# A change to a kernel

A Trainium2 kernel in raw Bass. Each change is traced through the code before it is run; then its result is given, and at the end why.

## The kernel

This version passes the check below. Parts that the changes do not touch are left out, as marked.

~~~python
from contextlib import ExitStack
import concourse.bass as bass
from concourse import mybir
F32 = mybir.dt.float32
BF16 = mybir.dt.bfloat16
ALU = mybir.AluOpType
ACT = mybir.ActivationFunctionType
AX_X = mybir.AxisListType.X
P = 128
B, S, D = 4, 512, 128
TPB = S // P
NT = B * TPB
NTOK = B * S
# ... lines 14 to 16 left out
E0, E1 = 8, 8
HID = 512
NH, DK = 16, 8
QG = NH // 4
PIECES = 6
KR = PIECES * DK
KM = KR + 3
HALF = 64
NBLK = NT + E1 - 1
VW = DK + 1
ATT_SCALE = float(DK) ** -0.5
DENSE = B * E0
# ... lines 29 to 35 stand in the diff
SPREADS = 4
ROW = D + 4
PACKS = {
# ... lines 39 to 50 left out
def offsets(fields):
    out, at = {}, 0
    for name, width in fields:
        out[name] = (at, at + width)
        at += width
    return out, at
def adaln_kernel(nc, x_in, mod_in, mixw_in, moe0_in, attn_in, moe1_in, const_in, bconst_in, kones_in, out):
    with ExitStack() as ctx:
# ... lines 59 to 61 left out
        def sem(name):
            if name not in sems:
                sems[name] = ctx.enter_context(nc.semaphore(name))
            return sems[name]
        ps = ctx.enter_context(nc.psum_tensor("ps", [P, 8, 512], F32))
        w = {}
        packed = {}
# ... lines 69 to 79 left out
        ident, identb = w["ident"], w["identb"]
        x = sb("x", [P, NT, D])
        rows = sb("rows", [P, NT, ROW])
        xn = rows[:, :, 0:D]
        hT = sb("hT", [P, NTOK])
        siluc = sb("siluc", [P, 8])
        modT = sb("modT", [P, 6, 2, B])
# ... lines 87 to 97 left out
        ARENA = 31328
        KAUG = ARENA - NH // 2 * S
        VA = KAUG - 2 * TPB * NH * 32
        arena = sb("arena", [P, ARENA])
        class Area:
            def __init__(self, room, size):
                self.room, self.size, self.at = room, size, 0
            def take(self, n, dt=F32):
                words = n if dt == F32 else n // 2
                v = self.room[:, self.at:self.at + words]
                self.at += words
                assert self.at <= self.size, self.at
                return v if dt == F32 else v.bitcast(dt)
        ar = Area(arena, ARENA)
# ... lines 112 to 140 left out
        ar = Area(arena, ARENA)
        off, total = offsets(PACKS["moe1"])
        packed["moe1"] = ar.take(total)
        for name, (lo, hi) in off.items():
            w[name] = packed["moe1"][:, lo:hi]
        later = ar.at
# ... lines 147 to 168 stand in the diff
        mres = ar.take(16).rearrange("p (q j) -> p q j", q=4)
        mpc = ar.take(2 * 48, BF16).rearrange("p (k q j i) -> p k q j i", k=2, q=4, j=4)
        mT = ar.take(2 * S, BF16).rearrange("p (k t) -> p k t", k=2)
        used = Area(packed["mod"], offsets(PACKS["mod"])[1])
        ot = used.take(S)
        rden = ar.take(16).rearrange("p (q j) -> p q j", q=4)
# ... lines 175 to 180 stand in the diff
        xb = ar.take(NBLK * ROW).rearrange("p (j d) -> p j d", d=ROW)
        xT = ar.take(2 * P).rearrange("p (k s) -> p k s", k=2)
        gs = ar.take(2 * HID).rearrange("p (k h) -> p k h", k=2)
        w1 = ar.take(2 * HID).rearrange("p (k h) -> p k h", k=2)
# ... lines 185 to 202 left out
        RING = 3
# ... lines 204 to 213 left out
        ring = []
        units, at_slot, maxima_done = [], [], [0]
# ... lines 216 to 222 left out
            return [bj for bj, at_it in ROPE_AT.items() if at_it == it and i == (1 if bj[1] == 2 else 5)]
        def parts_at(it):
# ... lines 225 to 234 stand in the diff
                        ring.append((("mx", it + 2, n), ("mx", 16 * (it + 2) + maxima_done[n + 1])))
                if i == 2 and 0 <= it + 1 < 16:
                    ring.append((("mT", it + 1), ("mT", it + 2)))
                if i == 3 and 0 <= it - 1:
                    ring.append((("oT", it - 1), ("at", it)))
                if i == 5 and it >= 4 and it % 4 == 0:
                    ring.append((("aT", it // 4 - 1), ("aT", it // 4)))
                if i == 7 and it >= 4 and it % 4 == 0:
                    ring.append((("ao", it // 4 - 1), ("x3", it // 4)))
                for b, j in ropes_at(it, i):
# ... lines 245 to 254 stand in the diff
                if ((0, 0, 0, 1, 1, 2), (0, 1, 2, 0, 1, 0))[a][c] == i:
                    queue.dma_start(qkd[b, a, :, :, c].rearrange("r h d t -> (r h) d t"), pc[:, a, i, :])\
                        .then_inc(sem(f"parts_out{a}" if b < 2 else "parts_late"), 16)
        def relayout(queue, name, b, r):
            for a in range(2):
                if r.start == 0 and b < 2:
                    queue.wait_ge(sem(f"parts_out{a}"), 16 * PIECES * (b + 1))
                elif r.start == 0:
                    queue.wait_ge(sem("parts_late"), 2 * 16 * PIECES * (b - 1))
                aug = (qaug, kaug)[a]
                for hh in range(2):
                    queue.dma_start(aug[HALF * hh:HALF * hh + KR, b % 2, r, :],
                                    qkd[b, a, r, hh].rearrange("r c d t -> (c d) r t")).then_inc(sem(name), 16)
        @block.sync
        def _(sp):
            sp.dma_start(x[:, :, :], x_in).then_inc(sem("ld_x"), 16)
            sp.dma_start(packed["mod"][:, :], mod_in).then_inc(sem("ld_mod"), 16)
            sp.dma_start(packed["const"][:, :], const_in).then_inc(sem("ld_const"), 16)
            sp.dma_start(packed["mixw"][:, :], mixw_in).then_inc(sem("ld_mixw"), 16)
            sp.dma_start(bconst[:, :], bconst_in).then_inc(sem("ld_bconst"), 16)
            sp.dma_start(packed["moe0"][:, :], moe0_in).then_inc(sem("ld_moe0"), 16)
            sp.dma_start(packed["attn"][:, :], attn_in).then_inc(sem("ld_attn"), 16)
            sp.wait_ge(sem("pool_const"), 3)
# ... lines 278 to 284 stand in the diff
            for i in range(DENSE):
                n, e = divmod(i, E0)
                if i >= SPREADS:
                    sp.wait_ge(sem("xm"), i - SPREADS + 1)
# ... lines 289 to 304 stand in the diff
                if g == 0 and b >= 2:
                    sp.wait_ge(sem("pv"), 4 * QG * (b - 1))
                for j in range(4):
# ... lines 308 to 313 stand in the diff
                sp.dma_start(xb[:, js, :], slots[:, js, :]).then_inc(sem(f"ld_moe1_{c}"), 16)
            sp.wait_ge(sem("returned"), 16 * NBLK)
            for b in range(B):
                sp.dma_start(yt[:, TPB * b:TPB * (b + 1), :], tokens_y[1 + b * S:1 + (b + 1) * S, :]
                             .rearrange("(t p) d -> p t d", p=P)).then_inc(sem(f"ld_moe1_{b}"), 16)
            for b in (1, 0, 2, 3):
# ... lines 320 to 323 left out
                ts = slice(TPB * b, TPB * (b + 1))
                sp.dma_start(out[:, ts, :], x[:, ts, :]).then_inc(sem("stored"), 16)
            sp.wait_ge(sem("stored"), 16 * B)
        def ln_stats(v, k, src, b):
            for t in range(TPB * b, TPB * (b + 1)):
                v.bn_stats(st[:, k, t, :], src[:, t, :]).then_inc(sem("ln_stats"), 1)
        def ln_moments(v, k, b):
            v.wait_ge(sem("ln_stats"), NT * k + TPB * (b + 1))
            for t in range(TPB * b, TPB * (b + 1)):
                v.bn_aggr(mv[:, k, t, :], st[:, k, t, :]).then_inc(sem("ln_moments"), 1)
        def ln_rstd(pool, k, b):
            ts = slice(TPB * b, TPB * (b + 1))
            pool.wait_ge(sem("ln_moments"), NT * k + TPB * (b + 1))
            if k == 0:
                pool.tensor_scalar(nmean[:, ts], mv[:, k, ts, 0], -1.0, None, ALU.mult)
            pool.tensor_scalar(rs[:, k, ts], mv[:, k, ts, 1], EPS, None, ALU.add).then_inc(sem("ln_var"), 1)
            pool.wait_ge(sem("ln_var"), B * k + b + 1)
            pool.tensor_tensor(rs[:, k, ts], rs[:, k, ts], neghalf[:, ts], ALU.pow).then_inc(sem("ln_rstd"), 1)
        def ln_apply(v, k, src, dst, b):
            v.wait_ge(sem("ln_rstd"), B * k + b + 1)
            for t in range(TPB * b, TPB * (b + 1)):
                v.tensor_scalar(dst[:, t, :], src[:, t, :], mv[:, k, t, 0:1], rs[:, k, t:t + 1],
                                ALU.subtract, ALU.mult).then_inc(sem("ln_out"), 1)
        def combine(engine, b, weighted, done, n):
            ts = slice(TPB * b, TPB * (b + 1))
# ... lines 349 to 353 left out
        def _(pool):
# ... lines 355 to 365 left out
            for i in range(NT + 3):
# ... lines 367 to 375 left out
                    pool.tensor_tensor(Dx[:, k], x3, w["D"].unsqueeze(2).to_broadcast([P, HEADS, HP]),
                                       ALU.mult).then_inc(sem("Dx"), 1)
# ... lines 378 to 391 left out
                if 0 <= i - 3:
                    t = i - 3
                    pool.wait_ge(sem("o_gated"), t + 1)
# ... lines 395 to 404 stand in the diff
                else:
                    pool.wait_ge(sem("yacc"), i)
                pool.tensor_tensor(yacc[:, ts], yacc[:, ts], pr[:, i % 2, :], ALU.add).then_inc(sem("yacc"), 1)
# ... lines 408 to 413 left out
                elif i == 11:
                    pool.wait_ge(sem("ld_attn"), 16)
# ... lines 416 to 446 stand in the diff
                pool.tensor_copy(mpc[:, k, :, :, 0], mx[:, k]).then_inc(sem("m_parts"), 1)
                pool.wait_ge(sem("m_parts"), 4 * s + 1)
                pool.tensor_tensor(mres[:, :, :], mx[:, k], mpc[:, k, :, :, 0], ALU.subtract).then_inc(sem("m_parts"), 1)
                pool.wait_ge(sem("m_parts"), 4 * s + 2)
                pool.tensor_copy(mpc[:, k, :, :, 1], mres[:, :, :]).then_inc(sem("m_parts"), 1)
                pool.wait_ge(sem("m_parts"), 4 * s + 3)
                pool.tensor_tensor(mpc[:, k, :, :, 2], mres[:, :, :], mpc[:, k, :, :, 1], ALU.subtract)\
                    .then_inc(sem("m_parts"), 1)
            def router_input(b, step):
                ts = slice(TPB * b, TPB * (b + 1))
# ... lines 457 to 460 left out
                    pool.wait_ge(sem("ln_out"), NT * 3 + TPB * (b + 3))
# ... lines 462 to 469 left out
            def late_relayout(b, g):
                pool.wait_ge(sem("pv"), 4 * (QG * (b - 2) + g + 1))
# ... lines 472 to 482 stand in the diff
                    b, a = parts_at(it)
                    rest(2 * b + a)
                    parts_out(pool, b, a, 0)
# ... lines 486 to 507 left out
                pool.wait_ge(sem("pr"), DENSE + j + 1)
# ... lines 509 to 515 left out
        def _(act):
# ... lines 517 to 519 left out
                act.wait_ge(sem("ln_rstd"), b + 1)
# ... lines 521 to 534 left out
            def mixer_in(b):
                act.wait_ge(sem("xnT_ps"), b + 1)
                act.activation(hT[:, b * S:(b + 1) * S], ps[:, 6 + b % 2, :], ACT.Identity,
                               scale=w["norm_w"], bias=w["norm_b"]).then_inc(sem("hT"), 1)
            mixer_in(0)
            mixer_in(1)
            def to_tokens(b):
                for c in range(3):
# ... lines 543 to 545 left out
                    ts = slice(TPB * b, TPB * (b + 1))
# ... lines 547 to 583 left out
            def hT_evac(k, layer, scale, bias, bank=6, sequences=range(B)):
                for b in sequences:
                    act.wait_ge(sem("xnT_ps"), B * (k - 1) + b + 1)
                    act.activation(hT[:, b * S:(b + 1) * S], ps[:, bank + b % 2, :], ACT.Identity,
                                   scale=modT[:, scale, layer, b:b + 1], bias=modT[:, bias, layer, b:b + 1])\
                        .then_inc(sem("hT"), 1)
# ... lines 590 to 628 left out
                    act.wait_ge(sem("sg"), j - 1)
                act.activation(gT[:, j % 2, :], ps[:, 2 + j % 2, :], ACT.Silu).then_inc(sem("sh"), 1)
            def shared_done(n):
                act.wait_ge(sem("z_acc"), 2 * (n + 1))
                act.activation(yacc[:, n * S:(n + 1) * S], ps[:, Z_BANK[n], :], ACT.Identity).then_inc(sem("z_sb"), 1)
# ... lines 634 to 640 left out
            for j in range(3, 8):
                shared_silu(j)
# ... lines 643 to 661 stand in the diff
                    act.wait_ge(sem("parts_late"), 2 * 16 * PIECES)
                elif b >= 1:
                    act.wait_ge(sem(f"parts_out{a}"), 16 * PIECES * b)
                act.activation(pc[:, a, 0, :], qk[:, a, :], ACT.Identity).then_inc(sem("part_hi"), 1)
            def part_mid(b, a):
                act.wait_ge(sem("res"), 2 * b + a + 1)
                act.activation(pc[:, a, 1, :], qk[:, a, :], ACT.Identity).then_inc(sem("part_mid"), 1)
            def probs(u):
# ... lines 670 to 675 left out
                act.activation(pt[:, u % 4, :, 0:n], ps[:, 4 + 2 * k:6 + 2 * k, 0:n], ACT.Exp,
                               scale=ATT_SCALE).then_inc(sem("probs"), 1)
            def values(b):
                k = ring_read(act, "va", b)
                act.wait_ge(sem("va_clear"), 2 * TPB + 1)
                if b >= 2:
# ... lines 682 to 702 stand in the diff
                        s = it - 1
                        act.wait_ge(sem("pv"), 4 * (s + 1))
                        if s >= 1:
                            act.wait_ge(sem("at"), s)
                        act.activation(ot[:, :], ps[:, 3, :], ACT.Identity).then_inc(sem("ot"), 1)
# ... lines 708 to 714 left out
                    if i == 5 and it >= 4 and it % 4 == 0:
                        k = ring_read(act, "aT", it // 4 - 1)
                        act.activation(aT[:, :], ps[:, k, :], ACT.Identity).then_inc(sem("aT"), 1)
                    if parts_at(it) and i == 3:
                        part_hi(*parts_at(it))
                    if parts_at(it) and i == 5:
                        part_mid(*parts_at(it))
                    if it in (4, 8) and i == 6:
                        values((it + 4) // 4)
            for b in range(B):
                act.wait_ge(sem("xnT_ps"), B * 3 + b + 1)
                act.activation(hT[:, b * S:(b + 1) * S], ps[:, 6 + b % 2, :], ACT.Identity).then_inc(sem("hT"), 1)
            act.wait_ge(sem("top_diff"), 1)
            act.activation(rt[:, 10, :, 0], rt[:, 9, :, 0], ACT.Exp).then_inc(sem("top_exp"), 1)
            for j in range(NBLK):
                act.wait_ge(sem("p1_ps"), DENSE + j + 1)
                if j >= 2:
                    act.wait_ge(sem("p2_ps"), DENSE + j - 1)
                act.activation(gs[:, j % 2, :], ps[:, j % 2, :], ACT.Gelu).then_inc(sem("h1"), 1)
        @block.vector
        def _(v):
# ... lines 736 to 755 left out
            v.tensor_scalar(g, g, 2.0, None, ALU.mult).then_inc(sem("modT"), 1)
            v.tensor_scalar(modT[:, 1:5:3], modT[:, 1:5:3], 1.0, None, ALU.add).then_inc(sem("modT"), 1)
            for i in range(B + 4):
                if i < B:
                    b, ts = i, slice(TPB * i, TPB * (i + 1))
                    if b < 2:
                        v.wait_ge(sem("ln_out"), TPB * (b + 1))
# ... lines 763 to 767 left out
                if 0 <= i - 1 < B:
                    b, ts = i - 1, slice(TPB * (i - 1), TPB * i)
# ... lines 770 to 928 left out
                v.wait_ge(sem("sh"), j + 1)
# ... lines 930 to 933 left out
                    .then_inc(sem("sg"), 1)
# ... lines 935 to 979 left out
                    v.wait_ge(sem("p3_ps"), i - 1)
# ... lines 981 to 983 left out
                    .then_inc(sem("xm"), 1)
            def mask(i):
                e = i % E0
                v.wait_ge(sem("p3_ps"), i + 1)
                v.wait_ge(sem("hot"), i + 1)
                v.scalar_tensor_tensor(out=s3[:, i % 2, :], in0=ps[:, 4 + i % 2, :], scalar=w["b3"][:, e:e + 1],
                                       in1=s3[:, i % 2, :], op0=ALU.add, op1=ALU.mult).then_inc(sem("s3"), 1)
            def product(i):
                e = i % E0
                v.wait_ge(sem("p2_ps"), i + 1)
                v.wait_ge(sem("s3"), i + 1)
                if i >= 2:
# ... lines 996 to 1001 stand in the diff
                    weigh(i + 1)
                if i < 32:
# ... lines 1004 to 1041 stand in the diff
                    v.wait_ge(sem("x3"), b + 1)
                    ln_stats(v, 4, x, b)
                elif step == 1:
# ... lines 1045 to 1047 left out
                elif step == 3:
                    v.wait_ge(sem("ln_out"), NT * 3 + TPB * (b + 3))
# ... lines 1050 to 1052 left out
                else:
                    v.wait_ge(sem("h4_scaled"), b + 1)
# ... lines 1055 to 1075 stand in the diff
                o4 = ps[:, k, :].rearrange("p (q j d) -> p q j d", q=4, j=4)
                if s >= 1:
                    v.wait_ge(sem("at"), s)
# ... lines 1079 to 1082 left out
                v.tensor_tensor(at[:, :, 4 * g:4 * g + 4, :], o4[:, :, :, 0:DK],
                                rden[:, :, :].unsqueeze(3).to_broadcast([P, 4, 4, DK]), ALU.mult).then_inc(sem("at"), 1)
            def attn_out(b):
                k = ring_read(v, "ao", b)
# ... lines 1087 to 1098 stand in the diff
                    if i == 3 and 0 <= it - 1:
                        o_norm(it - 1)
# ... lines 1101 to 1153 left out
                        v.wait_ge(sem("p1_ps"), DENSE + j - 1)
# ... lines 1155 to 1160 left out
                    v.wait_ge(sem("p2_ps"), DENSE + j + 1)
                    v.tensor_copy(ys[:, j, :], ps[:, 6 + j % 2, 0:D]).then_inc(sem("pr"), 1)
# ... lines 1163 to 1170 left out
        def _(pe):
# ... lines 1172 to 1179 left out
            pe.wait_ge(sem("modT"), 2)
# ... lines 1181 to 1192 left out
            def transposes(k, b, bank=6):
                pe.wait_ge(sem("ln_out"), NT * (k - 1) + TPB * (b + 3))
                if b >= 2:
                    pe.wait_ge(sem("hT"), B * (k - 1) + b - 1)
                for i in range(TPB):
                    mm = pe.transpose(ps[:, bank + b % 2, i * P:(i + 1) * P], xn[:, TPB * b + i, :], ident)
                mm.then_inc(sem("xnT_ps"), 1)
# ... lines 1200 to 1215 left out
                pe.wait_ge(sem("hT"), b + 1)
# ... lines 1217 to 1240 left out
                    pe.wait_ge(sem("hT"), B)
# ... lines 1242 to 1328 left out
                        pe.wait_ge(sem("hT"), B * (k - 1) + b)
# ... lines 1330 to 1333 left out
            def shared_in(j, bank):
                n, i = divmod(j, 2)
                ts = slice(n * S, (n + 1) * S)
                pe.wait_ge(sem("hT"), B + n + 1)
                if j >= 2:
                    pe.wait_ge(sem("sh"), j - 1)
                    pe.wait_ge(sem("sg"), j - 1)
# ... lines 1341 to 1346 left out
                pe.wait_ge(sem("sg"), j + 1)
                if n >= 2 and i == 0:
                    pe.wait_ge(sem("z_sb"), n - 1)
# ... lines 1350 to 1357 left out
                pe.wait_ge(sem("hT"), B + b + 1)
# ... lines 1359 to 1378 left out
            def expert_out(i):
                e = i % E0
                pe.wait_ge(sem("h1"), i + 1)
                if i >= 2:
# ... lines 1383 to 1431 stand in the diff
                    t = TPB * b + i
                    mm = pe.matmul(ps[:, k, i * P:(i + 1) * P], hT[:, t * P:(t + 1) * P], w["wv"], start=True,
                                   stop=True)
                mm.then_inc(sem("ring_ps"), 1)
            def scores(s, i):
                b, g = divmod(s, QG)
                if b >= 2 and i == 0:
                    pe.wait_ge(sem("aug_group"), 64 * (QG * (b - 2) + g + 1))
                elif g == 0 and i == 0:
                    pe.wait_ge(sem(f"aug_first{b}"), 128)
                elif b == 0 and g == 1 and i == 0:
                    pe.wait_ge(sem("aug0"), 64)
                k = ring_bank("mx", s, i)
                col = 0
                for qt, j in units[i]:
                    n = P * (qt + 1)
                    lo = HALF * (j % 2)
                    mm = pe.matmul(ps[:, k, col:col + n],
                                   qaug[lo:lo + KR, b % 2, 2 * g + j // 2, qt * P:(qt + 1) * P],
# ... lines 1451 to 1456 stand in the diff
                for qt in range(4):
                    mm = pe.transpose(ps[0:12, k, 64 * qt:64 * (qt + 1)].bitcast(BF16),
                                      mpc[:, s % 2, qt].rearrange("p j i -> p (j i)"), identb)
                mm.then_inc(sem("ring_ps"), 1)
            def scores_T(u):
# ... lines 1462 to 1469 left out
                for qh in range(2):
                    for hh in range(2):
                        bank, lo = 4 + 2 * (u % 2) + hh, HALF * hh
# ... lines 1473 to 1475 left out
                for hh in range(2):
                    bank, lo = 4 + 2 * (u % 2) + hh, HALF * hh
# ... lines 1478 to 1499 left out
                mm.then_inc(sem("ring_ps"), 1)
            def a_T(b):
                pe.wait_ge(sem("at"), 4 * (b + 1))
# ... lines 1503 to 1505 left out
                mm.then_inc(sem("ring_ps"), 1)
            def attn_out(b):
                pe.wait_ge(sem("aT"), b + 1)
                pe.wait_ge(sem("wog"), 1)
                k = ring_bank("ao", b)
                for qt in range(4):
# ... lines 1512 to 1526 stand in the diff
                            scores(it + 2, u)
                    if 0 <= it < 16:
# ... lines 1529 to 1538 left out
                        attn_out(it // 4 - 1)
                    for b, j in ropes_at(it, i):
# ... lines 1541 to 1548 stand in the diff
            pe.matmul(ps[:, 7, 0:NT * E1], w["tri"], hot, start=True, stop=True)
            pe.matmul(ps[:, 7, NT * E1:2 * NT * E1], ones[:, :], hot, start=True, stop=True).then_inc(sem("rank_ps"), 1)
# ... lines 1551 to 1565 left out
                    pe.wait_ge(sem("w1"), j + 1)
                    if j >= 2:
                        pe.wait_ge(sem("h1"), DENSE + j - 1)
# ... lines 1569 to 1571 left out
                    mm.then_inc(sem("p1_ps"), 1)
                if 0 <= i - 1 < NBLK:
                    j = i - 1
                    pe.wait_ge(sem("h1"), DENSE + j + 1)
                    if j >= 2:
                        pe.wait_ge(sem("pr"), DENSE + j - 1)
# ... lines 1578 to 1582 left out
                    mm.then_inc(sem("p2_ps"), 1)
def shape_constants():
# ... lines 1585 to 1590 left out
    cos = np.cos(ang)[:, d // 2].T
    sin = np.sin(ang)[:, d // 2].T * np.where(d % 2 == 0, -1.0, 1.0)[:, None]
    mask = np.zeros((P, 4 * P), np.float32)
# ... lines 1594 to 1666 left out
~~~

## The check

Each version is built for the chip and then run in the instruction-level simulator with its race detector on. The run must end, and the outputs must be finite and agree with the reference within bounds. A version can fail by a data race, a semaphore race, a deadlock, NaN or inf, wrong values, a read of memory that it has not written, or a refusal by the build. The simulator fills memory that was never written with NaN and refuses most reads of bytes that still belong to an earlier tile.

## Change 1, to the kernel above

~~~diff
--- before.py
+++ after.py
@@ -29,7 +29,6 @@
 NEG = -1e30
 MOD1_BANK = (5, 6, 7, 1)
 Z_BANK = (6, 0, 6, 0)
-Y0T_BANK = (0, 1, 6, 7)
 ROUTE0, ROUTE1 = 17, 22
 CHOSEN = 2.0 ** -120
 SHARED_AT = (4, 9, 14)
@@ -147,22 +146,18 @@
         rt = ar.take(12 * NT * 8).rearrange("p (i t e) -> p i t e", i=12, e=8)
         wT = sb("wT", [P, P])
         by_expert = rt[:, 6].rearrange("p t e -> p (t e)")
-        wb = ar.take(SPREADS * S).rearrange("p (k t) -> p k t", k=SPREADS)
-        xm = ar.take(2 * S).rearrange("p (k t) -> p k t", k=2)
-        gT = ar.take(4 * S).rearrange("p (k t) -> p k t", k=4)
-        s3 = ar.take(2 * S).rearrange("p (k t) -> p k t", k=2)
-        pr = ar.take(2 * S).rearrange("p (k t) -> p k t", k=2)
-        yacc = ar.take(NTOK)
-        assert ar.at <= VA
+        low = Area(arena, later)
+        yacc = low.take(NTOK)
+        xm = low.take(2 * S).rearrange("p (k t) -> p k t", k=2)
+        gT = low.take(2 * S).rearrange("p (k t) -> p k t", k=2)
+        wb = low.take(SPREADS * S).rearrange("p (k t) -> p k t", k=SPREADS)
+        s3 = low.take(2 * S).rearrange("p (k t) -> p k t", k=2)
+        pr = low.take(2 * S).rearrange("p (k t) -> p k t", k=2)
         wtop = sb("wtop", [P, NT])
         ar.at = later
         qaug = ar.take(2 * 8 * S, BF16).rearrange("p (k a t) -> p k a t", k=2, a=8)
         kaug = arena[:, KAUG:ARENA].bitcast(BF16).rearrange("p (k a t) -> p k a t", k=2, a=NH // 2)
         va = arena[:, VA:KAUG].rearrange("p (k t h d) -> p k t h d", k=2, t=TPB, h=NH)
-        used = Area(packed["moe0"], offsets(PACKS["moe0"])[1])
-        ropet = used.take(4 * S).rearrange("p (k t) -> p k t", k=4)
-        qk = used.take(2 * S).rearrange("p (k t) -> p k t", k=2)
-        junk = used.take(2 * S, BF16).rearrange("p (k t) -> p k t", k=2)
         pc = ar.take(6 * S, BF16).rearrange("p (a i t) -> p a i t", a=2, i=3)
         pt = ar.take(4 * 2 * S).rearrange("p (k a t) -> p k a t", k=4, a=2)
         mx = ar.take(2 * 16).rearrange("p (k q j) -> p k q j", k=2, q=4)
@@ -175,6 +170,9 @@
         at = ar.take(TPB * D).rearrange("p (q h d) -> p q h d", q=TPB, h=NH)
         aT = used.take(S)
         wog = used.take(B * D).rearrange("p (b d) -> p b d", b=B)
+        ropet = ar.take(4 * S).rearrange("p (k t) -> p k t", k=4)
+        qk = ar.take(2 * S).rearrange("p (k t) -> p k t", k=2)
+        junk = ar.take(2 * S, BF16).rearrange("p (k t) -> p k t", k=2)
         assert ar.at <= VA
         ar.at = later
         ar.take(12 * NT * 8)
@@ -225,10 +223,20 @@
             return {3: (2, 0), 4: (2, 1), 7: (3, 0), 8: (3, 1)}.get(it + 1)
         def ring_projection(b, j):
             ring.append(((("rope", b, j), ("rope", 4 * b + j + 1)) if j < 4 else (("va", b), ("va", b + 1))))
-        for b in (0, 1):
-            for j in range(5):
-                ring_projection(b, j)
-        for it in range(-2, 17):
+        for r in range(E0, DENSE):
+            n, k = r // E0 - 1, r % E0
+            if k == 2:
+                ring.append((("y0T", n), ("x2", n + 1)))
+            if k == 4:
+                ring.append((("x3T", n), ("hT", 2 * B + n + 1)))
+            if n < 2:
+                for j in {5: (0, 1), 6: (2, 3), 7: (4,)}.get(k, ()):
+                    ring_projection(n, j)
+            if r >= DENSE - 8:
+                for u in at_slot[r - DENSE + 8]:
+                    ring.append((("mx", 0, u), ("mx", maxima_done[u + 1])))
+        RING_MAIN = len(ring)
+        for it in range(-1, 17):
             for i in range(8):
                 if it + 2 < 16:
                     for n in at_slot[i]:
@@ -245,10 +253,21 @@
                     ring_projection(b, j)
                 if it in (4, 8) and i == 6:
                     ring_projection((it + 4) // 4, 4)
+                if (it, i) == (0, 1):
+                    ring.append((("y0T", B - 1), ("x2", B)))
+                if (it, i) == (3, 1):
+                    ring.append((("x3T", B - 1), ("hT", 3 * B)))
         ring_at = {item: n for n, (item, _) in enumerate(ring)}
+        def bank_of(n):
+            return n % 2 if n < RING_MAIN else (n - RING_MAIN) % RING
+        def ring_free(pe, bank, n):
+            earlier = [m for m in range(n) if bank_of(m) == bank]
+            if earlier:
+                reader, count = ring[earlier[-1]][1]
+                pe.wait_ge(sem(reader), count)
         def ring_read(engine, *item):
             engine.wait_ge(sem("ring_ps"), ring_at[item] + 1)
-            return ring_at[item] % RING
+            return bank_of(ring_at[item])
         def parts_out(queue, b, a, i):
             queue.wait_ge(sem(("part_hi", "part_mid", "parts")[i]), 2 * b + a + 1)
             for c in range(PIECES):
@@ -278,7 +297,10 @@
             sp.dma_start(slots_x.rearrange("(j p) d -> p j d", p=P), zeros[:, :].unsqueeze(1)
                          .to_broadcast([P, NBLK, ROW])).then_inc(sem("slots_clear"), 16)
             sp.wait_ge(sem("x1"), NT)
-            sp.dma_start(packed["moe1"][:, :], moe1_in).then_inc(sem("ld_moe1"), 16)
+            for k in range(2):
+                for hh in range(2):
+                    sp.dma_start(kaug[HALF * hh + KR:HALF * hh + KM, k, :, :], kones_in)\
+                        .then_inc(sem("aug_first0"), 16)
             sp.wait_ge(sem("wT"), 1)
             sp.dma_start(wd.rearrange("e (t p) -> (e t) p", p=P), wT[:, :]).then_inc(sem("weights_out"), 16)
             sp.wait_ge(sem("weights_out"), 16)
@@ -289,16 +311,13 @@
                     sp.wait_ge(sem("hot"), i - SPREADS + 1)
                 sp.dma_start(wb[:, i % SPREADS, :], wd[e:e + 1, n * S:(n + 1) * S].to_broadcast([P, S]))\
                     .then_inc(sem(f"spread{i % SPREADS}"), 16)
-            for k in range(2):
-                for hh in range(2):
-                    sp.dma_start(kaug[HALF * hh + KR:HALF * hh + KM, k, :, :], kones_in)\
-                        .then_inc(sem("aug_first0"), 16)
-            for b in range(2):
-                for i in range(3):
-                    parts_out(sp, b, 0, i)
-                    parts_out(sp, b, 1, i)
-                relayout(sp, f"aug_first{b}", b, slice(0, 2))
-                relayout(sp, ("aug0", "aug_first1")[b], b, slice(2, 8))
+                if i in (22, DENSE - 1):
+                    b = int(i > 22)
+                    for part in range(3):
+                        parts_out(sp, b, 0, part)
+                        parts_out(sp, b, 1, part)
+                    relayout(sp, f"aug_first{b}", b, slice(0, 2))
+                    relayout(sp, ("aug0", "aug_first1")[b], b, slice(2, 8))
             for s in range(NT):
                 sp.wait_ge(sem("mT"), s + 1)
                 b, g = divmod(s, QG)
@@ -308,6 +327,11 @@
                     lo = HALF * (j % 2) + KR
                     sp.dma_start(qaug[lo:lo + 3, b % 2, 2 * g + j // 2, :], mT[3 * j:3 * j + 3, s % 2, :])\
                         .then_inc(sem(f"m_rows{s % 2}"), 16)
+                if s in (2, 4, 6, 8):
+                    if s == 2:
+                        sp.wait_ge(sem("x2"), B)
+                    cs = slice((s // 2 - 1) * later // 4, s // 2 * later // 4)
+                    sp.dma_start(packed["moe1"][:, cs], moe1_in[:, cs]).then_inc(sem("ld_moe1"), 16)
             sp.wait_ge(sem("scattered"), 16 * NT)
             slots = slots_x.rearrange("(j p) d -> p j d", p=P)
             for c, js in enumerate(BLOCK_GROUPS):
@@ -395,10 +419,35 @@
                     pool.tensor_tensor(x[:, t, :], x[:, t, :], o[:, t % 2, :], ALU.add).then_inc(sem("x1"), 1)
                 if i >= 9 and i % TPB == 1:
                     ln_rstd(pool, 2, i // TPB - 2)
+            def rotate(i):
+                a = i % 2
+                pool.wait_ge(sem("rope"), 2 * (i + 1))
+                if i >= 2:
+                    pool.wait_ge(sem("parts"), i - 1)
+                pool.tensor_tensor(qk[:, a, :], ropet[:, 2 * a, :], ropet[:, 2 * a + 1, :], ALU.add)\
+                    .then_inc(sem("qk"), 1)
+            def rest(i):
+                a = i % 2
+                pool.wait_ge(sem("part_hi"), i + 1)
+                pool.tensor_tensor(qk[:, a, :], qk[:, a, :], pc[:, a, 0, :], ALU.subtract).then_inc(sem("res"), 1)
+            def last_part(i):
+                a = i % 2
+                pool.wait_ge(sem("part_mid"), i + 1)
+                pool.tensor_tensor(pc[:, a, 2, :], qk[:, a, :], pc[:, a, 1, :], ALU.subtract).then_inc(sem("parts"), 1)
             ln_rstd(pool, 2, B - 1)
             for i in range(32):
                 n, e = divmod(i, E0)
                 ts = slice(n * S, (n + 1) * S)
+                if n >= 1 and e == 2:
+                    ln_rstd(pool, 3, n - 1)
+                if 1 <= n < 3 and e in (5, 6):
+                    rotate(2 * (n - 1) + e - 5)
+                if 1 <= n < 3 and e == 7:
+                    rest(2 * (n - 1))
+                if n >= 2 and e == 0:
+                    rest(2 * (n - 2) + 1)
+                if n >= 2 and e in (1, 2):
+                    last_part(2 * (n - 2) + e - 1)
                 pool.wait_ge(sem("pr"), i + 1)
                 if e == 0:
                     pool.wait_ge(sem("z_sb"), n + 1)
@@ -416,31 +465,6 @@
                     pool.wait_ge(sem("mod0"), 2 * B)
                     pool.tensor_tensor(wog[:, :, :], mod1[:, :, 0:D], w["wo"].unsqueeze(1).to_broadcast([P, B, D]),
                                        ALU.mult).then_inc(sem("wog"), 1)
-            def rotate(i):
-                a = i % 2
-                pool.wait_ge(sem("rope"), 2 * (i + 1))
-                if i >= 2:
-                    pool.wait_ge(sem("parts"), i - 1)
-                pool.tensor_tensor(qk[:, a, :], ropet[:, 2 * a, :], ropet[:, 2 * a + 1, :], ALU.add)\
-                    .then_inc(sem("qk"), 1)
-            def rest(i):
-                a = i % 2
-                pool.wait_ge(sem("part_hi"), i + 1)
-                pool.tensor_tensor(qk[:, a, :], qk[:, a, :], pc[:, a, 0, :], ALU.subtract).then_inc(sem("res"), 1)
-            def last_part(i):
-                a = i % 2
-                pool.wait_ge(sem("part_mid"), i + 1)
-                pool.tensor_tensor(pc[:, a, 2, :], qk[:, a, :], pc[:, a, 1, :], ALU.subtract).then_inc(sem("parts"), 1)
-            ln_rstd(pool, 3, 0)
-            ln_rstd(pool, 3, 1)
-            rotate(0)
-            rotate(1)
-            rest(0)
-            rest(1)
-            last_part(0)
-            last_part(1)
-            ln_rstd(pool, 3, 2)
-            ln_rstd(pool, 3, 3)
             def max_parts(s):
                 k = s % 2
                 pool.wait_ge(sem("mx"), 16 * (s + 1))
@@ -472,11 +496,10 @@
                 if b > 2 or g > 0:
                     pool.wait_ge(sem("aug_group"), 64 * (QG * (b - 2) + g))
                 relayout(pool, "aug_group", b, slice(2 * g, 2 * g + 2))
-            for stage in (rotate, rest, last_part):
-                stage(2)
-                stage(3)
             for it in range(-1, 15):
                 max_parts(it + 1)
+                if it == 0:
+                    ln_rstd(pool, 3, B - 1)
                 if it in (4, 5, 8, 9):
                     late_relayout(2 if it < 8 else 3, 2 * (it % 4))
                 if parts_at(it):
@@ -643,19 +666,6 @@
                 if j % 2 == 1:
                     shared_done(j // 2 - 1)
             shared_done(B - 1)
-            for i in range(32):
-                n, e = divmod(i, E0)
-                act.wait_ge(sem(f"spread{i % SPREADS}"), 16 * (i // SPREADS + 1))
-                if i >= 2:
-                    act.wait_ge(sem("pr"), i - 1)
-                act.activation(s3[:, i % 2, :], wb[:, i % SPREADS, :], ACT.Sign).then_inc(sem("hot"), 1)
-                act.wait_ge(sem("p1_ps"), i + 1)
-                if i >= 2:
-                    act.wait_ge(sem("p2_ps"), i - 1)
-                elif i == 0:
-                    act.wait_ge(sem("sg"), 8)
-                act.activation(gT[:, i % 2, :], ps[:, 2 + i % 2, :], ACT.Silu, bias=w["b1"][:, e:e + 1])\
-                    .then_inc(sem("h1"), 1)
             def part_hi(b, a):
                 act.wait_ge(sem("qk"), 2 * b + a + 1)
                 if b == 3:
@@ -682,21 +692,43 @@
                     act.wait_ge(sem("pv"), 4 * QG * (b - 1))
                 act.activation(va[:, b % 2, :, :, 0:DK], ps[:, k, :].rearrange("p (t h d) -> p t h d", t=TPB, h=NH),
                                ACT.Identity).then_inc(sem("va"), 1)
-            hT_evac(3, 1, 1, 0, bank=4, sequences=range(0, 1))
-            part_hi(0, 0)
-            part_hi(0, 1)
-            part_mid(0, 0)
-            part_mid(0, 1)
-            hT_evac(3, 1, 1, 0, bank=4, sequences=range(1, 2))
-            values(0)
-            for a in range(2):
-                part_hi(1, a)
-            for a in range(2):
-                part_mid(1, a)
-            values(1)
-            hT_evac(3, 1, 1, 0, bank=4, sequences=range(2, B))
-            for it in range(-2, 17):
+            def gated(n):
+                ts = slice(n * S, (n + 1) * S)
+                act.wait_ge(sem("yacc"), 8 * (n + 1))
+                act.activation(yacc[:, ts], yacc[:, ts], ACT.Identity, scale=modT[:, 5, 0, n:n + 1])\
+                    .then_inc(sem("y0"), 1)
+            def x3_T(n):
+                k = ring_read(act, "x3T", n)
+                act.activation(hT[:, n * S:(n + 1) * S], ps[:, k, :], ACT.Identity, scale=modT[:, 1, 1, n:n + 1],
+                               bias=modT[:, 0, 1, n:n + 1]).then_inc(sem("hT"), 1)
+            for i in range(32):
+                n, e = divmod(i, E0)
+                act.wait_ge(sem(f"spread{i % SPREADS}"), 16 * (i // SPREADS + 1))
+                if i >= 2:
+                    act.wait_ge(sem("pr"), i - 1)
+                act.activation(s3[:, i % 2, :], wb[:, i % SPREADS, :], ACT.Sign).then_inc(sem("hot"), 1)
+                act.wait_ge(sem("p1_ps"), i + 1)
+                if i >= 2:
+                    act.wait_ge(sem("p2_ps"), i - 1)
+                elif i == 0:
+                    act.wait_ge(sem("sg"), 8)
+                act.activation(gT[:, i % 2, :], ps[:, 2 + i % 2, :], ACT.Silu, bias=w["b1"][:, e:e + 1])\
+                    .then_inc(sem("h1"), 1)
+                if n >= 1:
+                    if e == 1:
+                        gated(n - 1)
+                    if e == 4:
+                        x3_T(n - 1)
+                if 1 <= n < 3 and e == 7:
+                    values(n - 1)
+                    part_hi(n - 1, 0)
+                if n >= 2 and e in (0, 1, 2):
+                    (part_hi, part_mid, part_mid)[e](n - 2, (1, 0, 1)[e])
+            gated(B - 1)
+            for it in range(-1, 17):
                 for i in range(8):
+                    if (it, i) == (3, 2):
+                        x3_T(B - 1)
                     if 0 <= it < 16:
                         probs(8 * it + i)
                     if i == 1 and it >= 1:
@@ -996,6 +1028,35 @@
                     v.wait_ge(sem("yacc"), i - 1)
                 v.scalar_tensor_tensor(out=pr[:, i % 2, :], in0=ps[:, 6 + i % 2, :], scalar=w["b2"][:, e:e + 1],
                                        in1=s3[:, i % 2, :], op0=ALU.add, op1=ALU.mult).then_inc(sem("pr"), 1)
+            def rope(b, j):
+                k = ring_read(v, "rope", b, j)
+                if b >= 1:
+                    v.wait_ge(sem("qk"), 2 * (b - 1) + j // 2 + 1)
+                v.tensor_tensor(ropet[:, j, :], ps[:, k, :], w[("cos", "sin")[j % 2]], ALU.mult)\
+                    .then_inc(sem("rope"), 1)
+            def residual(n):
+                tt = slice(TPB * n, TPB * (n + 1))
+                k = ring_read(v, "y0T", n)
+                v.tensor_tensor(x[:, tt, :], x[:, tt, :], ps[:, k, :].rearrange("p (t d) -> p t d", t=TPB),
+                                ALU.add).then_inc(sem("x2"), 1)
+                v.wait_ge(sem("x2"), n + 1)
+                ln_stats(v, 3, x, n)
+                ln_moments(v, 3, n)
+            def maximum(s, u):
+                k = ring_read(v, "mx", s, u)
+                if u == 0 and s >= 2:
+                    v.wait_ge(sem("m_parts"), 4 * (s - 1))
+                col = 0
+                for c, (qt, j) in enumerate(units[u]):
+                    n = P * (qt + 1)
+                    done = 16 * s + maxima_done[u] + c
+                    if done >= 2:
+                        v.wait_ge(sem("mx"), done - 1)
+                    v.tensor_tensor_reduce(out=junk[:, done % 2, 0:n], in0=ps[:, k, col:col + n],
+                                           in1=w["mask"][:, (3 - qt) * P:4 * P], scale=1.0, scalar=3 * NEG,
+                                           op0=ALU.add, op1=ALU.max, accum_out=mx[:, s % 2, qt, j:j + 1])\
+                        .then_inc(sem("mx"), 1)
+                    col += n
             weigh(0)
             for i in range(33):
                 if i + 1 < 32:
@@ -1004,38 +1065,19 @@
                     mask(i)
                 if i >= 1:
                     product(i - 1)
+                n, e = i // E0 - 1, i % E0
+                if 0 <= n < 3:
+                    if e == 2:
+                        residual(n)
+                    if e == 3:
+                        ln_apply(v, 3, x, xn, n)
+                if 0 <= n < 2 and e in (5, 6):
+                    rope(n, 2 * (e - 5))
+                    rope(n, 2 * (e - 5) + 1)
+                if 24 <= i < 32:
+                    for u in at_slot[i - 24]:
+                        maximum(0, u)
             v.wait_ge(sem("p3_ps"), 32)
-            def rope(b, j):
-                k = ring_read(v, "rope", b, j)
-                if b >= 1:
-                    v.wait_ge(sem("qk"), 2 * (b - 1) + j // 2 + 1)
-                v.tensor_tensor(ropet[:, j, :], ps[:, k, :], w[("cos", "sin")[j % 2]], ALU.mult)\
-                    .then_inc(sem("rope"), 1)
-            def gated(n):
-                ts = slice(n * S, (n + 1) * S)
-                v.wait_ge(sem("yacc"), 8 * (n + 1))
-                v.tensor_scalar(yacc[:, ts], yacc[:, ts], modT[:, 5, 0, n:n + 1], None, ALU.mult)\
-                    .then_inc(sem("y0"), 1)
-            def residual(n):
-                tt = slice(TPB * n, TPB * (n + 1))
-                v.wait_ge(sem("y0T_ps"), n + 1)
-                v.tensor_tensor(x[:, tt, :], x[:, tt, :], ps[:, Y0T_BANK[n], :].rearrange("p (t d) -> p t d", t=TPB),
-                                ALU.add).then_inc(sem("x2"), 1)
-                v.wait_ge(sem("x2"), n + 1)
-                ln_stats(v, 3, x, n)
-                ln_moments(v, 3, n)
-            gated(0)
-            gated(1)
-            residual(0)
-            residual(1)
-            ln_apply(v, 3, x, xn, 0)
-            for i in range(4):
-                rope(0, i)
-            gated(2)
-            gated(3)
-            residual(2)
-            residual(3)
-            ln_apply(v, 3, x, xn, 1)
             def router_input(b, step):
                 ts = slice(TPB * b, TPB * (b + 1))
                 if step == 0:
@@ -1055,21 +1097,6 @@
                     v.tensor_tensor(xn[:, ts, :], xn[:, ts, :],
                                     mod1[:, b, D:2 * D].unsqueeze(1).to_broadcast([P, TPB, D]), ALU.add)\
                         .then_inc(sem("h4"), 1)
-            def maximum(s, u):
-                k = ring_read(v, "mx", s, u)
-                if u == 0 and s >= 2:
-                    v.wait_ge(sem("m_parts"), 4 * (s - 1))
-                col = 0
-                for c, (qt, j) in enumerate(units[u]):
-                    n = P * (qt + 1)
-                    done = 16 * s + maxima_done[u] + c
-                    if done >= 2:
-                        v.wait_ge(sem("mx"), done - 1)
-                    v.tensor_tensor_reduce(out=junk[:, done % 2, 0:n], in0=ps[:, k, col:col + n],
-                                           in1=w["mask"][:, (3 - qt) * P:4 * P], scale=1.0, scalar=3 * NEG,
-                                           op0=ALU.add, op1=ALU.max, accum_out=mx[:, s % 2, qt, j:j + 1])\
-                        .then_inc(sem("mx"), 1)
-                    col += n
             def o_norm(s):
                 b, g = divmod(s, QG)
                 k = ring_read(v, "oT", s)
@@ -1087,12 +1114,12 @@
                 tt = slice(TPB * b, TPB * (b + 1))
                 v.tensor_tensor(x[:, tt, :], x[:, tt, :], ps[:, k, :].rearrange("p (t d) -> p t d", t=TPB), ALU.add)\
                     .then_inc(sem("x3"), 1)
-            for j in range(4):
-                rope(1, j)
-            ln_apply(v, 3, x, xn, 2)
-            ln_apply(v, 3, x, xn, 3)
-            for it in range(-2, 17):
+            for it in range(-1, 17):
                 for i in range(8):
+                    if (it, i) == (0, 3):
+                        residual(B - 1)
+                    if (it, i) == (2, 7):
+                        ln_apply(v, 3, x, xn, B - 1)
                     if it + 2 < 16:
                         for u in at_slot[i]:
                             maximum(it + 2, u)
@@ -1383,49 +1410,15 @@
                     pe.wait_ge(sem("pr"), i - 1)
                 pe.matmul(ps[:, 6 + i % 2, :], w["w2"][:, e * D:(e + 1) * D], gT[:, i % 2, :], start=True,
                           stop=True).then_inc(sem("p2_ps"), 1)
-            pe.wait_ge(sem("sh"), 8)
-            pe.wait_ge(sem("z_sb"), B)
-            for i in range(32):
-                e = i % E0
-                pe.wait_ge(sem("xm"), i + 1)
-                if i >= 2:
-                    pe.wait_ge(sem("h1"), i - 1)
-                    pe.wait_ge(sem("s3"), i - 1)
-                pe.matmul(ps[:, 2 + i % 2, :], w["w1"][:, e * D:(e + 1) * D], xm[:, i % 2, :], start=True,
-                          stop=True).then_inc(sem("p1_ps"), 1)
-                pe.matmul(ps[:, 4 + i % 2, :], w["w3"][:, e * D:(e + 1) * D], xm[:, i % 2, :], start=True,
-                          stop=True).then_inc(sem("p3_ps"), 1)
-                if i >= 1:
-                    expert_out(i - 1)
-            expert_out(31)
-            pe.wait_ge(sem("h1"), 32)
-            pe.wait_ge(sem("s3"), 32)
             def ring_bank(*item):
                 n = ring_at[item]
-                if n >= RING:
-                    reader, count = ring[n - RING][1]
-                    pe.wait_ge(sem(reader), count)
-                return n % RING
+                ring_free(pe, bank_of(n), n)
+                return bank_of(n)
             def project(b, j):
                 k = ring_bank("rope", b, j)
                 pe.wait_ge(sem("hT"), 2 * B + b + 1)
                 pe.matmul(ps[:, k, :], w[("wq", "wqs", "wk", "wks")[j]], hT[:, b * S:(b + 1) * S], start=True,
                           stop=True).then_inc(sem("ring_ps"), 1)
-            def y0_T(n):
-                pe.wait_ge(sem("y0"), n + 1)
-                for i in range(TPB):
-                    mm = pe.transpose(ps[:, Y0T_BANK[n], i * P:(i + 1) * P],
-                                      yacc[:, n * S + i * P:n * S + (i + 1) * P], ident)
-                mm.then_inc(sem("y0T_ps"), 1)
-            y0_T(0)
-            y0_T(1)
-            transposes(3, 0, bank=4)
-            pe.wait_ge(sem("ld_attn"), 16)
-            for i in range(4):
-                project(0, i)
-            y0_T(2)
-            y0_T(3)
-            transposes(3, 1, bank=4)
             def project_values(b):
                 k = ring_bank("va", b)
                 for i in range(TPB):
@@ -1451,6 +1444,50 @@
                                    kaug[lo:lo + KR, b % 2, 2 * g + j // 2, 0:n], start=True, stop=True)
                     col += n
                 mm.then_inc(sem("ring_ps"), 1)
+            def y0_T(n):
+                k = ring_bank("y0T", n)
+                pe.wait_ge(sem("y0"), n + 1)
+                for i in range(TPB):
+                    mm = pe.transpose(ps[:, k, i * P:(i + 1) * P], yacc[:, n * S + i * P:n * S + (i + 1) * P], ident)
+                mm.then_inc(sem("ring_ps"), 1)
+            def x3_T(n):
+                k = ring_bank("x3T", n)
+                pe.wait_ge(sem("ln_out"), NT * 2 + TPB * (n + 3))
+                for i in range(TPB):
+                    mm = pe.transpose(ps[:, k, i * P:(i + 1) * P], xn[:, TPB * n + i, :], ident)
+                mm.then_inc(sem("ring_ps"), 1)
+            pe.wait_ge(sem("sh"), 8)
+            pe.wait_ge(sem("z_sb"), B)
+            for i in range(32):
+                e = i % E0
+                pe.wait_ge(sem("xm"), i + 1)
+                if i >= 2:
+                    pe.wait_ge(sem("h1"), i - 1)
+                    pe.wait_ge(sem("s3"), i - 1)
+                pe.matmul(ps[:, 2 + i % 2, :], w["w1"][:, e * D:(e + 1) * D], xm[:, i % 2, :], start=True,
+                          stop=True).then_inc(sem("p1_ps"), 1)
+                pe.matmul(ps[:, 4 + i % 2, :], w["w3"][:, e * D:(e + 1) * D], xm[:, i % 2, :], start=True,
+                          stop=True).then_inc(sem("p3_ps"), 1)
+                if i >= 1:
+                    expert_out(i - 1)
+                n, e = i // E0 - 1, i % E0
+                if n >= 0:
+                    if e == 2:
+                        y0_T(n)
+                    if e == 4:
+                        x3_T(n)
+                if 0 <= n < 2:
+                    if e in (5, 6):
+                        project(n, 2 * (e - 5))
+                        project(n, 2 * (e - 5) + 1)
+                    if e == 7:
+                        project_values(n)
+                if i >= 24:
+                    for u in at_slot[i - 24]:
+                        scores(0, u)
+            expert_out(31)
+            pe.wait_ge(sem("h1"), 32)
+            pe.wait_ge(sem("s3"), 32)
             def maxima_T(s):
                 pe.wait_ge(sem("m_parts"), 4 * (s + 1))
                 k = ring_bank("mT", s)
@@ -1512,15 +1549,9 @@
                     mm = pe.matmul(ps[:, k, qt * P:(qt + 1) * P], aT[:, qt * P:(qt + 1) * P], wog[:, b, :], start=True,
                                    stop=True)
                 mm.then_inc(sem("ring_ps"), 1)
-            for b in range(2):
-                for j in range(4):
-                    if b > 0:
-                        project(b, j)
-                project_values(b)
-            for it in range(-2, 17):
-                if it == -1:
-                    transposes(3, 2, bank=4)
-                    transposes(3, 3, bank=4)
+            for it in range(-1, 17):
+                if it == 0:
+                    pe.wait_ge(sem("pr"), DENSE)
                 for i in range(8):
                     if it + 2 < 16:
                         for u in at_slot[i]:
@@ -1541,8 +1572,12 @@
                         project(b, j)
                     if it in (4, 8) and i == 6:
                         project_values((it + 4) // 4)
+                    if (it, i) == (0, 1):
+                        y0_T(B - 1)
+                    if (it, i) == (3, 1):
+                        x3_T(B - 1)
             pe.wait_ge(sem("probs"), 128)
-            pe.wait_ge(sem("ld_moe1"), 16)
+            pe.wait_ge(sem("ld_moe1"), 64)
             router(4, w["wr"], "gate1_ps")
             pe.wait_ge(sem("route"), ROUTE1)
             hot = rt[:, 5].rearrange("p t e -> p e t")
~~~

### Trace

1. Diff in order.
- `Y0T_BANK` is removed.
- yacc, xm, gT (4 slots to 2), wb, s3 and pr move into arena words 0 up to `later`. ropet, qk and junk move out of the moe0 pack to the end of the attention area.
- The ring gets a main part (`n % 2`) and then a tail (`% RING`). It takes in y0T, x3T, the projections and the maxima of s=0. `ring_free` is new.
- SP: the kones DMAs move earlier, parts and relayout go at i=22 and 31, and moe1 loads in four chunks (`ld_moe1` 64).
- Pool: rotate, rest, last_part and `ln_rstd(3)` enter the expert loop.
- Act: gated, x3_T, values and the parts enter the expert loop.
- Vector: residual, ln_apply, rope and `maximum(0)` enter the expert loop.
- PE: y0_T, x3_T, project and scores enter the expert loop. The old block goes, with `pe.wait_ge(sem("ld_attn"), 16)` in it.

2. Space. The low area takes 2048+1024+1024+2048+1024+1024 = 8192 words against `later`. The attention area takes qaug 4096, pc 1536, pt 4096, mx 32, mres 16, mpc 48, mT 512, rden 16, at 512, ropet 2048, qk 1024, junk 512 = 14448. VA = 31328-4096-4096 = 23136, so `later` must lie in 8192..8688. The moe1 widths are left out, so this cannot be closed further. Eight experts' worth of weights of that size is plausible.

3. gT with two slots. Printed uses are `gT[:, j % 2, :]` and `gT[:, i % 2, :]`. The vector line behind `sg` is left out, as is the mixer layout under words 0..8191. No finding can rest on either.

4. Does the moe1 load overwrite live data? The first chunk follows `sp.wait_ge(sem("x2"), B)`. x2=4 needs y0T(3) read from PSUM, hence `y0`=4, hence `yacc`=32, hence all pr products. PE's reads of gT lie before p2_ps 32. The xm reads precede p3_ps 32, which mask(31) and the later vector wait cover. The chunks end at `4 * later // 4`, and 4*16 = 64 is what PE awaits. SP stops at s=2, while the residual comes at (0,3) and mT(2) comes at it=1, so there is no cycle.

5. First ring trips. Banks: y0T(0) 0, x3T(0) 1, rope(0,0) 0, rope(0,1) 1, rope(0,2) 0, rope(0,3) 1, va(0) 0.
- i=9: act gated(0) needs yacc 8.
- i=10: PE y0_T(0), vector residual(0), pool ln_rstd(3,0).
- i=11: ln_apply.
- i=12: PE x3_T(0), act x3_T(0), hT=9.
- i=13: PE project(0,0) needs x2>=1 and hT>=9. project(0,1) needs hT>=9. The vector engine then ropes after product(12), whose matmul expert_out(12) is before project. Each waits on something already issued.

6. Middle trip, n=2. Act i=15 does values(0) and part_hi(0,0); pool i=15 does rest(0). At 16 part_hi(0,1) meets rest(1). At 17 part_mid(0,0) meets last_part(0), where pool waits before pr 18 and act needs only pr 16 and yacc 16. At 18 part_mid(0,1) meets last_part(1). SP at i=22 finds `parts` at 2 or coming, since pool reaches it at i=18. No cycle. values(0) needs `va_clear` 9, whose increments are left out.

7. scores(0,·) at i=24 wait for `aug_first0` 128: four kones DMAs give 64 and relayout of slice 0:2 gives four more, 64. The sum is 128, so only full completion meets it.

8. Ring tail. Bank 2 is first used after RING_MAIN, with no earlier ring entry. PE has passed `h1` 32, so act's last read of bank 2 is over. Banks 4 and 5 are covered by `s3` 32, and 6 and 7 by `pr` DENSE at it=0. y0T(3) at (0,1) is read at (0,3). Each s has 5120 columns in units of 512, about ten units over eight slots. Up to two mx entries and mT may follow before the residual, so mT may wait for x2=4. The vector engine does not need mT to reach (0,3). This does not deadlock.

9. x3T(3): ln_apply at (2,7), transpose at (3,1), act at (3,2) gives hT=12, equal to `3 * B`. ropes for b=3 come at it=7 and later. Counts agree.

10. Removed waits. The old block held `pe.wait_ge(sem("ld_attn"), 16)` directly before project(0,0). The new PE loop has no such wait. Who orders the DMA write of `packed["attn"]` against PE reading `w["wq"]` at i=13? The fields of the pack are left out, but the old wait's place says the projection weights are in it.
- Pool waits for ld_attn only at i==11, after incrementing yacc to 12.
- What PE knows at i=13: xm>=14 from weigh(13) at vector trip 12, after product(10), which waited yacc>=9. expert_out(12) needs h1 13 and pr>=11, again product(10). hT 9 comes from act trip 12, whose waits are pr>=11 and older ones.
- ln_rstd(3,0) sits at pool i=10, before that wait.
No printed chain passes pool's i=11, and `wog` is awaited by PE only in attn_out.

11. Could another DMA's completion serve? SP issues attn after moe0, and later DMAs on that queue (spreads) are awaited. The Trainium skill's DMA page says completion is not FIFO per issuing engine and that only the full semaphore count shows the data landed. So a spread's count is not taken here to order the attn load. An earlier PE or vector wait on `ld_attn` could stand in left-out lines; the old wait just before the first projection suggests it was the needed one.

12. Other loads: cos, sin and mask look to come from shape_constants. For kones, `sp.wait_ge(sem("x1"), NT)` still precedes them and no expert buffer lies above VA.

13. Weighing. The ring, deadlock and overwrite questions close on printed lines. The open place is project(0,0) reading wq with no printed wait on `ld_attn` before it on PE. In time the load is long over, so values would be right, but a race detector would report it if nothing orders the two. The forecast is a data race between that DMA and the PE read, with the reservation that a left-out wait might order it.

Verdict before the run: it fails with a data race (chance of passing: 42 in 100).

### Result

The version deadlocked.

~~~text
DeadlockException: Deadlock detected!
simulate(): machine quiescent with 34 timeline(s) still parked — deadlock:
  core 0 I-1050: parked on SemWait { wait: SyncWait { sync_type: semaphore, id: 173, ant_name: Some("posu"), wait_mode: sem_ge_imm, wait_value: Some(1), wait_reg: None }, receive_overhead_ns: 8 }
  core 0 I-2388: parked on SemWait { wait: SyncWait { sync_type: semaphore, id: 183, ant_name: Some("xnT_ps"), wait_mode: sem_ge_imm, wait_value: Some(13), wait_reg: None }, receive_overhead_ns: 8 }
  core 0 I-301: parked on SemWait { wait: SyncWait { sync_type: semaphore, id: 132, ant_name: Some("scattered"), wait_mode: sem_ge_imm, wait_value: Some(256), wait_reg: None }, receive_overhead_ns: 0 }
  core 0 I-4537: parked on SemWait { wait: SyncWait { sync_type: semaphore, id: 246, ant_name: Some("gate1_ps"), wait_mode: sem_ge_imm, wait_value: Some(1), wait_reg: None }, receive_overhead_ns: 7 }
[cut]
~~~

## Trying a fix

The message, which is cut, parks I-2388 on `xnT_ps` at 13. The printed wait with that value is Act's `act.wait_ge(sem("xnT_ps"), B * 3 + b + 1)` at b=0. Only `transposes` increments `xnT_ps` in the printed lines, once per sequence. The change replaced the four `transposes(3, b, bank=4)` calls by `x3_T`, which increments `ring_ps`. Layers 1 and 2 give 8, so layer 4 now gives 9 to 12. Act never writes `hT`, and `gate1_ps`, `posu` and `scattered` likely starve behind it. Act's wait needs `B * 2 + b + 1`; extra increments would only keep up a dead count. The same deleted block also held PE's `ld_attn` wait (step 10), and no printed PE wait on `ld_attn` replaces it before `project(0, 0)`, so it returns before the expert loop.

~~~diff
--- before.py
+++ after.py
@@ -755,5 +755,5 @@
                         values((it + 4) // 4)
             for b in range(B):
-                act.wait_ge(sem("xnT_ps"), B * 3 + b + 1)
+                act.wait_ge(sem("xnT_ps"), B * 2 + b + 1)
                 act.activation(hT[:, b * S:(b + 1) * S], ps[:, 6 + b % 2, :], ACT.Identity).then_inc(sem("hT"), 1)
             act.wait_ge(sem("top_diff"), 1)
@@ -1457,4 +1457,5 @@
                     mm = pe.transpose(ps[:, k, i * P:(i + 1) * P], xn[:, TPB * n + i, :], ident)
                 mm.then_inc(sem("ring_ps"), 1)
+            pe.wait_ge(sem("ld_attn"), 16)
             pe.wait_ge(sem("sh"), 8)
             pe.wait_ge(sem("z_sb"), B)
~~~

Act's four waits become 9 to 12, exactly what the router's transposes should now supply, so each copy into `hT` follows its own transpose. The `hT` counts stay as they were, because `x3_T` on Act still gives 9 to 12 there. The `ld_attn` wait cannot block, since SP issues that load before any wait. The remaining risk is the last phase, which this version never reached: a left-out reader of the four-part `ld_moe1` may still await 16. Chance of passing: 80 in 100.

The patched version passed the check.

The run confirms that the cured count ends the deadlock in the check; the patched version was not run on a chip. The `xnT_ps` hunk is a cure. The restored `ld_attn` wait was not tested alone, so no run shows it to be needed, and it may add order that other waits already give. It holds PE's expert loop until that load lands. The totals of 8 and 12, and the router's calls of `transposes`, rest on left-out lines.

## Why change 1 failed

A wait for at least a count is never met when its threshold lies above the total of all increments; this follows from the code and the first message. Before the change, the four calls `transposes(3, 0..3, bank=4)` supplied increments 9 to 12, so 13 was the first layer-4 transpose. Likely the PE stops too: its `pe.wait_ge(sem("hT"), B * (k - 1) + b)` at k=4, b=1 waits for `hT` >= 13, while Act's `x3_T(B - 1)` left it at 12. A chip would hang in the same way (not run).

The trace in hindsight. Step 10 lists what the removed block takes with it, but only the `ld_attn` wait. It never lists the increments that went with `transposes(3, ...)`. Step 9 checks `hT` and closes with "Counts agree", and no step recounts `xnT_ps`. Step 13 is therefore false where it says that the deadlock question closes on printed lines. Step 9 also places the ropes for b=3 at it=7 and later, which the printed lines do not support. `parts_at` looks up `it + 1`, so the parts (3, 0) fall at it=6, and `part_hi(3, 0)` there waits for a `qk` count that needs the first two of those ropes. `ROPE_AT` is left out, and this slip does not bear on the result.

The lost increments and the unchanged threshold are both printed. They give the deadlock before any run, provided that the old total was 16, just enough for the last wait; that total rests on left-out lines.

The data race forecast in steps 10, 11 and 13 was not what the run reported. The patched version puts the `ld_attn` wait back, so its pass does not show whether that wait was needed. The printed lines of the failing version show no PE wait on `ld_attn` before `project(0, 0)`, and other waits may still give the order. The sums in step 2 and the counts of steps 5 to 7 hold on recount.

To carry over. When a change replaces a helper that increments one counting semaphore by a helper that increments another, recount the old semaphore's total and shift every later threshold on it, including those in lines the diff leaves alone.
